# A change to a kernel

A Trainium2 kernel in raw Bass. Each change is traced through the code before it is run; then its result is given, and at the end why.

## The inputs

From the reference program:

~~~python
kernel_name = 'mk_sandwich_d2_jaxref_r8_966fe1'
~~~

The reference program's inputs, by name, type and shape:

~~~text
L0_attn_hidden_states: float32 [2, 512, 512]
L0_attn_W_in: float32 [2048, 512]
L0_attn_conv_w: float32 [1024, 4]
L0_attn_conv_b: float32 [1024]
L0_attn_W_x: float32 [64, 1024]
L0_attn_W_dt: float32 [1024, 32]
L0_attn_b_dt: float32 [1024]
L0_attn_A_log: float32 [1024, 16]
L0_attn_D: float32 [1024]
L0_attn_W_out: float32 [512, 1024]
L0_ffn_gate_qweight: int32 [64, 1376]
L0_ffn_gate_scales: float16 [4, 1376]
L0_ffn_gate_zeros: int32 [4, 172]
L0_ffn_up_qweight: int32 [64, 1376]
L0_ffn_up_scales: float16 [4, 1376]
L0_ffn_up_zeros: int32 [4, 172]
L0_ffn_down_qweight: int32 [172, 512]
L0_ffn_down_scales: float16 [11, 512]
L0_ffn_down_zeros: int32 [11, 64]
L1_attn_Wq: float32 [512, 16, 32]
L1_attn_bq: float32 [16, 32]
L1_attn_Wk: float32 [512, 16, 1]
L1_attn_bk: float32 [16, 1]
L1_attn_Wv: float32 [512, 16, 1]
L1_attn_bv: float32 [16, 1]
L1_ffn_gate_w: float32 [512, 8]
L1_ffn_up_w: float32 [512, 1024]
L1_ffn_down_w: float32 [1024, 512]
L1_ffn_fc1_w: float32 [512, 256]
L1_ffn_fc2_w: float32 [256, 512]
L1_ffn_expert_w: float32 [256, 256]
L1_ffn_ln_gamma: float32 [512]
L1_ffn_ln_beta: float32 [512]
~~~

## The kernel

This version passes the check below. Parts that the changes do not touch are left out, as marked.

~~~python
import numpy as np
import concourse.bass as bass
from concourse import mybir
from contextlib import ExitStack
F32 = mybir.dt.float32
F16 = mybir.dt.float16
F32R = mybir.dt.float32r
I32 = mybir.dt.int32
ALU = mybir.AluOpType
ACT = mybir.ActivationFunctionType
AX = mybir.AxisListType
P = 128
NB = 2
L = 512
NT = L // P
H = 512
KH = H // P
DIN = 1024
DC = DIN // P
NS = 16
R = 32
KCONV = 4
# ... lines 23 to 32 left out
DBS = 3
SG = 4
GN = NS // SG
QP = GN * KH // 2
NCH = NB * DC
NPAIR = NCH * QP
SZ = 2 * KH * P + H
SLOTS = 4
BIG = 1e30
TINY = 1e-20
EPS = 1e-5
# ... lines 44 to 49 stand in the diff
    c, q = divmod(i, QP)
    return q in POOL_C[0 if c in POOL_MORE else c % 2]
def dve_c(i):
# ... lines 53 to 60 stand in the diff
        (3, 3): [("x", 1, 5)], (4, 0): [("x", 1, 6), ("cv", 1, 5)], (4, 1): [("x", 1, 7), ("cv", 1, 6)],
        (4, 2): [("cv", 1, 7)], (5, 0): [("gate", 1, 0)], (5, 1): [("ssm", 1)], (5, 2): [("gate", 1, 1)],
        (5, 3): [("ms", 1)],
        (6, 2): [("gate", 1, 2)], (6, 3): [("gate", 1, 3)], (7, 1): [("gate", 1, 4)], (7, 2): [("gate", 1, 5)],
        (7, 3): [("gate", 1, 6)], (8, 0): [("gate", 1, 7)], (8, 1): [("out", 0, 0)], (8, 3): [("out", 0, 1)],
        (9, 1): [("out", 0, 2)], (9, 3): [("out", 0, 3)],
        (10, 1): [("ft", 0)], (10, 2): [("ft", 1)], (11, 1): [("w1", 0)], (11, 2): [("w1", 1)],
        (11, 3): [("wr", 0)], (12, 1): [("wr", 1)], (12, 2): [("wr", 2)], (12, 3): [("wr", 3)],
        (13, 0): [("tr", "ffn", 0, 0)], (13, 1): [("tr", "ffn", 0, 1)], (13, 3): [("tr", "ffn", 0, 2)],
        (14, 0): [("tr", "ffn", 0, 3)],
# ... lines 71 to 81 stand in the diff
    for cc in range(NCH):
        for s in range(GN):
            if item in side_work(cc, s):
                return cc * QP + 2 * s
# ... lines 86 to 93 stand in the diff
    items += [("out", 1, t) for t in range(NT)]
    for i in range(IC):
        items += [("g", 0, i), ("u", 0, i)]
        if i >= TURN_FIRST:
            items += [("tr", "ffn", 1, i - TURN_FIRST)]
    for i in range(IC):
        items += [("g", 1, i), ("u", 1, i)]
# ... lines 101 to 129 left out
def build(nc, x_in, ident_in, meanmat_in, shift_in, shifts_in, w_in, conv_in, par_in, alog_in, wx_in, wdt_in,
# ... lines 131 to 133 left out
    LN = ln_order()
    NG = len(LN)
    XN = {}
    for item in WORK:
# ... lines 138 to 143 left out
    with ExitStack() as ctx:
        def sem(name):
            return ctx.enter_context(nc.semaphore(name))
# ... lines 147 to 149 left out
        def at(name, kb, shape, dt=F32):
            return nc.alloc_sbuf_tensor_at(name, [P, *shape], dt, offset=base + int(kb * KB))
        x = at("x", 0, [NB * NT, H])
        ident = at("ident", 16, [P])
# ... lines 154 to 157 left out
        mv = at("mv", 17, [NG, NT, 2])
        std = at("std", 18, [NG, NT])
        rstd = at("rstd", 18.5, [NG, NT])
# ... lines 161 to 168 left out
        snmr = at("snmr", 26.96875, [NT])
# ... lines 170 to 177 left out
        wdt = at("wdt", 22, [DIN])
# ... lines 179 to 184 left out
        bc = at("bc", 59, [2 * GN, L])
        hc = at("hc", 75, [HCS, 2, L])
        rep_dt = at("rep_dt", 91, [2, KH, L])
        rep_du = at("rep_du", 107, [2, KH, L])
        u0 = at("u0", 123, [DC, L])
# ... lines 190 to 193 left out
        dbu = at("dbu", 171, [DBS, 2, L])
        al4 = at("al4", 171, [KH, DC, NS])
        am4 = at("am4", 173, [KH, DC, NS])
        du_t = at("du_t", 183, [L])
        sel = at("sel", 185, [P // SG, SG])
# ... lines 199 to 204 left out
        xn = at("xn", 195, [2, H])
        xs = [at(f"xs{n}", k, [L]) for n, k in enumerate([195, 197])]
        cdiag = [at(f"cdiag{n}", k, [KCONV, P]) for n, k in enumerate([185, 201])]
        ssm = at("ssm", 199, [L])
        sq = at("sq", 201, [L])
# ... lines 210 to 215 stand in the diff
        zs = at("zs", 81.5, [IPAD], F16)
        zo = at("zo", 84.25, [IPAD], F16)
        zdr = at("zdr", 87, [H // 8], I32)
# ... lines 219 to 280 left out
        psum = ctx.enter_context(nc.psum_tensor("psum", [P, 8, L], F32))
        Y_BANK, RING = 4, 5
        ld_xt = [sem(f"ld_xt{t}") for t in range(NT)]
        ld_x1 = sem("ld_x1")
        ld_ident = sem("ld_ident")
        ld_const = sem("ld_const")
        ld_conv = sem("ld_conv")
        ld_wxs = sem("ld_wxs")
        xh_ready = sem("xh_ready")
        xT_ready = sem("xT_ready")
# ... lines 291 to 297 stand in the diff
        ld_b = [[sem(f"ld_b{b}_{n}") for n in range(GN)] for b in range(NB)]
        ld_c = [[sem(f"ld_c{b}_{n}") for n in range(GN)] for b in range(NB)]
        ld_rdt = [sem(f"ld_rdt{n}") for n in range(2)]
# ... lines 301 to 312 left out
        work_ready = sem("work_ready")
# ... lines 314 to 327 left out
        sp_ready = sem("sp_ready")
        first_stats = sem("first_stats")
        first_std = sem("first_std")
        sel_ready = sem("sel_ready")
# ... lines 332 to 338 stand in the diff
        stk_ready = sem("stk_ready")
        gate_copied = [sem(f"gate_copied{b}") for b in range(NB)]
        eps_ready = sem("eps_ready")
        exp_done = sem("exp_done")
        bmul_done = sem("bmul_done")
# ... lines 344 to 353 left out
        snmr_ready = sem("snmr_ready")
# ... lines 355 to 390 left out
        def bank(item):
            return psum[:, RING + ring(item)[0], :]
        def taken_sem(item):
            return taken[ring(item)[0]]
        def wait_work(eng, item):
            eng.wait_ge(work_ready, WORK[item] + 1)
        def wait_taken(eng, item):
            eng.wait_ge(taken_sem(item), ring(item)[1] + 1)
# ... lines 399 to 404 left out
        def _(sp_):
            def load(dst, src, s):
                sp_.dma_start(dst, src).then_inc(s, 16)
            def spread(src, k):
                return src[k * P // KH:(k + 1) * P // KH, :].rearrange("d n -> d () n")\
                    .broadcast_to([P // SG, SG, src.shape[1]])
            for t in range(NT):
                load(x[:, t, :], x_in[t * P:(t + 1) * P, :], ld_xt[t])
# ... lines 413 to 424 stand in the diff
            load(zr[0:2 * KH, :], zgu_in, ld_z)
            load(zs[0:2 * KH, :], sgu_in, ld_z)
            load(zdr[0:IC, :], zd_in, ld_z)
            load(zds[0:IC, :], sd_in, ld_z)
            load(shifts[:], shifts_in, ld_z)
            for k in range(KH):
                load(al4[:, k].rearrange("p c n -> p (c n)"), spread(alog_in, k), ld_const)
# ... lines 432 to 438 left out
            def store_bc(b):
                sp_.wait_ge(ssmn_ready, b + 1)
                sp_.dma_start(bc_dram[b], ssmn[R:R + 2 * NS, :]).then_inc(bc_stored, 16)
                if b == 0:
                    sp_.wait_ge(z_done, 2)
                    gu = 2 * KH * P
                    for n, (of_gu, of_d) in enumerate([(zo, zdo), (zs, zds)]):
                        sp_.dma_start(c_dram[:, n, 0:gu].rearrange("i (r n) -> r i n", n=P),
                                      of_gu[0:2 * KH, :].rearrange("r (i n) -> r i n", n=P)).then_inc(z_stored, 16)
                        sp_.dma_start(c_dram[:, n, gu:], of_d[0:IC, :]).then_inc(z_stored, 16)
# ... lines 449 to 455 stand in the diff
                    wait_c(sp_, (DC - 1) * QP + 2 * n + 1)
                a = NS + SG * n
                load(bc[:, GN + n, :], bc_dram[b:b + 1, a:a + SG, :].broadcast_to([P // SG, SG, L]), ld_c[b][n])
            def store_rep(cc):
                sp_.wait_ge(dut_ready, 2 * cc - 1)
                sp_.dma_start(rep_dram[1, cc], du_t[:]).then_inc(rep_stored, 16)
                sp_.wait_ge(dut_ready, 2 * cc)
                sp_.dma_start(rep_dram[0, cc], dt_t[:]).then_inc(rep_stored, 16)
                sp_.wait_ge(rep_stored, 32 * cc)
            def load_rep(cc):
                if cc >= 2:
                    sp_.wait_ge(exp_done, (cc - 1) * QP)
# ... lines 468 to 474 stand in the diff
            for n in range(GN):
                load_b(0, n)
                load_c(0, n)
            for cc in range(1, DC):
                store_rep(cc)
                load_rep(cc)
                if cc == DC - 2:
                    wait_taken(sp_, ("x", 1, DC - 1))
# ... lines 483 to 504 left out
            wait_taken(sp_, ("gate", 1, DC - 1))
# ... lines 506 to 510 left out
            wait_taken(sp_, ("out", 0, NT - 1))
            sp_.wait_ge(z_stored, 64)
# ... lines 513 to 518 left out
            for h in range(KH):
                wait_taken(sp_, ("wr", h))
                sp_.dma_start(wr_dram[h * P:(h + 1) * P, :], wr_t[h][:]).then_inc(wr_stored, 16)
            sp_.wait_ge(wr_stored, 16 * KH)
            stage(1)
            sp_.wait_ge(y_taken, NCH)
            stage(2)
            def stage_again(i):
                sp_.wait_ge(wlo_gu, i - SLOTS + 1)
# ... lines 528 to 558 left out
        def _(pe):
            def start(item):
                used = ring(item)[1]
                if used:
                    pe.wait_ge(taken_sem(item), used)
# ... lines 564 to 588 left out
            def ssm_first(c):
                pe.wait_ge(u_ready, c + 1)
                last = pe.matmul(psum[0:2 * R, 0, :], wx[:, c, :], u0[:, c, :], start=(c == 0), stop=(c == DC - 1))
                if c == DC - 1:
                    last.then_inc(ssm_ready, 1)
# ... lines 594 to 598 left out
            def ms_part(b):
                item = ("ms", b)
                start(item)
                pe.wait_ge(sq_ready, b + 1)
                product(item, [(meanmat[0:2 * R, :], sq[0:2 * R, :])], rows=2 * R).then_inc(work_ready, 1)
            def dt_part(cc):
                item = ("dt", cc)
                b, c = divmod(cc, DC)
                pe.wait_ge(ssmn_ready, b + 1)
                start(item)
                product(item, [(wdt[0:2 * R + 1, c * P:(c + 1) * P], ssmn[0:2 * R + 1, :])]).then_inc(work_ready, 1)
            def gate_part(b, c):
                item = ("gate", b, c)
                start(item)
                product(item, [(w_g[:, k, c * P:(c + 1) * P], xT[:, k, :]) for k in range(KH)])\
                    .then_inc(work_ready, 1)
            def turn_fc1(k):
# ... lines 616 to 620 left out
                last.then_inc(work_ready, 1)
            def w1_part(m):
# ... lines 623 to 626 left out
                product(item, [(expw[:, k, m * P:(m + 1) * P], fc1t[:, k, :]) for k in range(LAT)])\
                    .then_inc(work_ready, 1)
            def wr_part(h):
# ... lines 630 to 633 left out
                product(item, [(w1t[:, m, h * P:(h + 1) * P], fc2w[:, m, :]) for m in range(LAT)])\
                    .then_inc(work_ready, 1)
# ... lines 636 to 643 left out
            def out_partial(t):
# ... lines 645 to 647 left out
                product(item, [(u0[:, c, t * P:(t + 1) * P], wout[:, c, :]) for c in range(PARTS)])\
                    .then_inc(work_ready, 1)
            def out_part(b, t):
                item = ("out", b, t)
                start(item)
                product(item, [(gated[b][:, c, t * P:(t + 1) * P], wout[:, c, :])
                               for c in range(PARTS * b, DC)])\
                    .then_inc(work_ready, 1)
            def qkv_part(b):
                pe.wait_ge(ld_att, 16 * 7)
                pe.wait_ge(wq_done, 2)
                for t in range(NT):
                    wait_taken(pe, ("tr", "att", b, t))
                start(("qkv", b))
                for t in range(NT):
# ... lines 663 to 679 stand in the diff
                    start(item)
                for k in range(2 * h, 2 * h + 2):
                    last = pe.matmul(bank(item), w_g[:, k, c * P:(c + 1) * P], xT[:, k, :], start=(k == 0),
                                     stop=(k == KH - 1))
                if h == 1:
# ... lines 685 to 717 stand in the diff
            for cc in range(NCH):
                b, c = divmod(cc, DC)
                for s in range(GN):
                    for item in side_work(cc, s):
                        if item[0] == "dt":
                            dt_part(item[1])
                        if item[0] == "tr":
# ... lines 725 to 733 left out
                        if item[0] == "x":
                            if item[2] == 0:
                                for t in range(NT):
                                    wait_taken(pe, ("tr", "ssm", 1, t))
# ... lines 738 to 766 left out
            pe.wait_ge(y_taken, NCH)
# ... lines 768 to 813 left out
            def w_halves(name, k, cols, v_hi, v_lo):
                _, w_hi, w_lo = moe_w[name]
# ... lines 816 to 901 left out
        def _(dve):
            n_chain = [0]
            def link(ins):
                n_chain[0] += 1
                ins.then_inc(dve_chain, 1)
                dve.wait_ge(dve_chain, n_chain[0])
            def stats(group, tiles):
                n = LN[group]
                for j, tile in enumerate(tiles):
                    last = dve.bn_stats(bst[:, j, :], tile)
                link(last)
                for j in range(len(tiles)):
                    last = dve.bn_aggr(mv[:, n, j, :], bst[:, j, :])
                last.then_inc(stats_ready, 1)
                dve.wait_ge(stats_ready, n + 1)
            def inv_std(group, tiles):
                n = LN[group]
                dve.wait_ge(std_ready, n + 1)
# ... lines 920 to 923 left out
            def x_tiles(b):
                return [x[:, b * NT + t, :] for t in range(NT)]
            def norm_tile(layer, b, t, dst):
                n = XN[(layer, b, t)]
                if n >= 2:
                    back = [k for k, v in XN.items() if v == n - 2][0]
                    wait_work(dve, ("tr",) + back)
                dve.tensor_scalar(dst[:, n % 2, :], x[:, b * NT + t, :], mean_of((layer, b), t),
                                  rstd_of((layer, b), t), ALU.subtract, ALU.mult).then_inc(xn_ready, 1)
            def conv(b, c):
                item = ("x", b, c)
                dve.wait_ge(conv_ready, b * DC + c + 1)
                a, src = u[b][:, c, :], bank(item)
                for j in range(1, KCONV):
# ... lines 938 to 940 left out
                    if j < KCONV - 1:
                        link(last)
                last.then_inc(taken_sem(item), 1)
# ... lines 944 to 946 left out
            def scan(i):
                two = slice(2 * (i % 2), 2 * (i % 2) + 2)
# ... lines 949 to 955 stand in the diff
                    .then_inc(scan_done, 1)
            def times_c(i):
                n = i % QP // 2
                two = slice(2 * (i % 2), 2 * (i % 2) + 2)
                dve.wait_ge(scan_done, i + 1)
                if i % (DC * QP) < QP:
                    dve.wait_ge(ld_c[i // (DC * QP)][n], 16)
# ... lines 963 to 966 left out
            def dt_sum(cc):
                item = ("dt", cc)
                dve.wait_ge(sp_ready, cc + 1)
                dve.scalar_tensor_tensor(dt_t[:], bank(item), 0.0, dt_t[:], ALU.max, ALU.add)\
                    .then_inc(taken_sem(item), 1)
# ... lines 972 to 977 left out
            def normed_ssm(b):
# ... lines 979 to 983 left out
                dve.nop().then_inc(taken_sem(item), 1)
# ... lines 985 to 989 left out
            def scaled(i):
# ... lines 991 to 994 left out
                dve.tensor_tensor(w32[i % SLOTS][:], z, sc, ALU.mult).then_inc(w32_done, 1)
# ... lines 996 to 1001 left out
            def low_turned(b, tiles=range(NT)):
                for t in tiles:
# ... lines 1004 to 1006 left out
                    dve.tensor_tensor(xf_lo[b][:, :, cols], bank(item).rearrange("p (k t) -> p k t", k=KH),
                                      xf_hi[b][:, :, cols], ALU.subtract).then_inc(taken_sem(item), 1)
            def low_moe(b):
                for t in range(NT):
# ... lines 1011 to 1013 left out
                    dve.tensor_tensor(xm_lo[b][:, :, cols], bank(item).rearrange("p (k t) -> p k t", k=KH),
                                      xm_hi[b][:, :, cols].bitcast(F32), ALU.subtract).then_inc(taken_sem(item), 1)
            dve.memset(epst[:, 0:1], EPS).then_inc(eps_ready, 1)
            dve.memset(epst[:, 1:2], EPS_RMS).then_inc(eps_ready, 1)
            def first_of(t):
                dve.wait_ge(ld_xt[t], 16)
                link(dve.bn_stats(bst[:, t, :], x[:, t, :]))
                dve.bn_aggr(mv[:, LN[("ssm", 0)], t, :], bst[:, t, :]).then_inc(first_stats, 1)
# ... lines 1022 to 1024 left out
                norm_tile("ssm", 0, t, xn)
# ... lines 1026 to 1033 left out
            for t in range(NT):
# ... lines 1035 to 1037 left out
                dve.tensor_tensor(xl[:, :, cols], bank(item).rearrange("p (k t) -> p k t", k=KH),
                                  xh[:, :, cols].bitcast(F32), ALU.subtract).then_inc(taken_sem(item), 1)
            dve.memset(ssmn[64:65, :], 1.0).then_inc(bias_ready, 1)
            dve.memset(wdt[R:2 * R, :], 0.0).then_inc(bias_ready, 1)
            dve.wait_ge(ld_ident, 16)
            link(dve.tensor_reduce(sel1[:], ident[:].rearrange("p (k d) -> p d k", k=KH), AX.X, ALU.add))
            dve.tensor_copy(sel[:], sel1[:].unsqueeze(2).broadcast_to([P, P // SG, SG])).then_inc(sel_ready, 1)
            dve.tensor_reduce(mask[:], ident[:].rearrange("p (d j) -> p j d", j=SG), AX.X, ALU.add)
            link(dve.tensor_reduce(stk[:], ident[:].rearrange("p (d j) -> p d j", j=SG), AX.X, ALU.add))
            def zero_points(words, rows, width, raw, done):
# ... lines 1048 to 1053 left out
                dve.tensor_scalar(done[0:rows, :], raw[0:rows, :], 1.0, None, ALU.add).then_inc(z_done, 1)
            def own_decay():
                flat = am4[:].rearrange("p k c n -> p (k c n)").rearrange("p (m j) -> p m j", j=SG)
                link(dve.tensor_tensor(flat,
                                       al4[:].rearrange("p k c n -> p (k c n)").rearrange("p (m j) -> p m j", j=SG),
                                       mask[:].unsqueeze(1).broadcast_to([P, KH * DC * GN, SG]), ALU.mult))
                dve.tensor_reduce(aneg[:].rearrange("p k c g -> p (k c g)"), flat, AX.X, ALU.add)\
                    .then_inc(stk_ready, 1)
            for c in range(DC):
                if c == 0:
                    dve.wait_ge(ld_conv, 16 * 2)
                conv(0, c)
# ... lines 1066 to 1074 stand in the diff
            link(dve.tensor_copy(ssm[0:64, :], psum[0:64, 0, :]))
            zero_points(zdr, IC, H, zdi, zdo)
# ... lines 1077 to 1101 stand in the diff
                scan(i)
                if not on_pool(i):
# ... lines 1104 to 1110 stand in the diff
                for t in range(NT):
                    if i == pair_of(("tr", "ffn", 0, t)) + 3:
                        low_turned(0, [t])
            unpack(0)
            take_y(NCH - 1)
            def ffn_times(b, i):
# ... lines 1117 to 1121 left out
                dve.tensor_tensor(it[:, k % 2, :], sg[:, k % 2, :], bank(("u", b, i)), ALU.mult)\
                    .then_inc(taken_sem(("u", b, i)), 1)
# ... lines 1124 to 1131 left out
            def ffn_stats16(b):
# ... lines 1133 to 1141 left out
                dve.tensor_scalar(ve16[:, b, :, 0], m16[:, b, :, 1], EPS16, None, ALU.add).then_inc(stats_ready, 1)
# ... lines 1143 to 1152 left out
            def att_scores(b):
                item = ("qkv", b)
                wait_work(dve, item)
                dve.tensor_tensor(qkv[:], bank(item)[:, 0:NT * QKV].rearrange("p (a b) -> p a b", a=NT),
                                  bqkv[:].unsqueeze(1).broadcast_to([P, NT, QKV]), ALU.add)\
                    .then_inc(taken_sem(item), 1)
# ... lines 1159 to 1360 left out
        def _(act):
            n_chain = [0]
            def link(ins):
                n_chain[0] += 1
                ins.then_inc(act_chain, 1)
                act.wait_ge(act_chain, n_chain[0])
            def root(group, tiles):
                n = LN[group]
                act.wait_ge(stats_ready, n + 1)
                link(act.activation(std[:, n, 0:tiles], mv[:, n, 0:tiles, 1], ACT.Ln, bias=epst[:, 0:1]))
                act.activation(rstd[:, n, 0:tiles], std[:, n, 0:tiles], ACT.Exp, scale=-0.5)\
                    .then_inc(std_ready, 1)
# ... lines 1373 to 1380 left out
            def keep_gate(b, c):
                item = ("gate", b, c)
                wait_work(act, item)
                act.copy(gated[b][:, c, :], bank(item)).then_inc(taken_sem(item), 1)
            def silu_gates(b, h):
                part = slice(4 * h, 4 * h + 4)
                for c in range(4 * h, 4 * h + 4):
                    wait_taken(act, ("gate", b, c))
                act.activation(gated[b][:, part, :], gated[b][:, part, :], ACT.Silu).then_inc(gate_done, 1)
            def silu_u(h):
                part = slice(4 * h, 4 * h + 4)
                for c in range(4 * h, 4 * h + 4):
                    wait_taken(act, ("x", 1, c))
                act.activation(u1[:, part, :], u1[:, part, :], ACT.Silu).then_inc(u_ready, 1)
            def conv_tap(b, c):
                item = ("x", b, c)
                wait_work(act, item)
                act.activation(u[b][:, c, :], bank(item), ACT.Identity, bias=par[:, 0, c:c + 1],
                               scale=convw[:, c, KCONV - 1:KCONV]).then_inc(conv_ready, 1)
            def take_x(c):
                item = ("x", 1, c)
                wait_work(act, item)
                act.copy(xs[c % 2][:], bank(item)).then_inc(xs_ready, 1)
# ... lines 1404 to 1410 left out
            def take_conv(c):
                item = ("x", 1, c)
                act.wait_ge(cv_ready, c + 1)
                act.activation(u1[:, c, :], bank(item), ACT.Identity, bias=par[:, 0, c:c + 1])\
                    .then_inc(taken_sem(item), 1)
            def conv_silu(c):
                wait_taken(act, ("x", 0, c))
                act.activation(u0[:, c, :], u0[:, c, :], ACT.Silu).then_inc(u_ready, 1)
            def square(b):
                if b == 0:
                    act.wait_ge(ssm_ready, 1)
                    act.activation(sq[0:64, :], psum[0:64, 0, :], ACT.Square).then_inc(sq_ready, 1)
                else:
                    item = ("ssm", 1)
                    wait_work(act, item)
                    act.copy(ssm[0:64, :], bank(item)[0:64, :]).then_inc(sq_taken, 1)
                    act.activation(sq[0:64, :], bank(item)[0:64, :], ACT.Square).then_inc(sq_ready, 1)
                    act.wait_ge(sq_ready, 2)
                    act.wait_ge(sq_taken, 1)
                    act.nop().then_inc(taken_sem(item), 1)
            def inv_rms(b):
                item = ("ms", b)
                wait_work(act, item)
                link(act.activation(rr[0:64, :], bank(item)[0:64, :], ACT.Ln, bias=epst[0:64, 1:2]))
                act.activation(bank(item)[0:64, :], rr[0:64, :], ACT.Exp, scale=-0.5).then_inc(rr_ready, 1)
# ... lines 1436 to 1444 stand in the diff
            def sp_exp(cc):
                link(act.activation(dt_t[:], dt_t[:], ACT.Exp, scale=-1.0))
            def sp_log(cc):
                act.activation(dt_t[:], dt_t[:], ACT.Ln, bias=1.0).then_inc(sp_ready, 1)
# ... lines 1449 to 1459 left out
            def decay(i):
                cc, q = divmod(i, QP)
                c, n = cc % DC, q // 2
                free_pair(i)
                if i == 0:
# ... lines 1465 to 1471 stand in the diff
                    k = 2 * (q % 2) + e
                    last = act.activation(psum[:, 2 * (i % 2) + e, :], rep_dt[:, cc % 2, k, :], ACT.Exp,
                                          scale=aneg[:, k, c, n:n + 1])
                last.then_inc(exp_done, 1)
            def take_out(t):
                item = ("out", 0, t)
                wait_work(act, item)
                act.activation(obuf[0][:, t, :], bank(item), ACT.Identity, accum_out=asum[:, t:t + 1])\
                    .then_inc(taken_sem(item), 1)
            def take_partial(t):
                item = ("part", t)
                wait_work(act, item)
                act.copy(obuf[1][:, t, :], bank(item)).then_inc(taken_sem(item), 1)
            def norm_ssm(t):
                n = XN[("ssm", 1, t)]
                back = [k for k, v in XN.items() if v == n - 2][0]
                wait_work(act, ("tr",) + back)
                act.wait_ge(snmr_ready, 1)
                act.activation(xn[:, n % 2, :], x[:, NT + t, :], ACT.Identity, bias=snmr[:, t:t + 1],
                               scale=rstd[:, LN[("ssm", 1)], t:t + 1]).then_inc(xn_ready, 1)
# ... lines 1492 to 1502 left out
            def own_root(group, dst, done):
# ... lines 1504 to 1506 left out
                act.activation(rstd[:, n, 0:NT], std[:, n, 0:NT], ACT.Exp, scale=-0.5).then_inc(std_ready, 1)
# ... lines 1508 to 1510 left out
                ins.then_inc(done, 1)
            def norm_ffn(t):
                n = XN[("ffn", 0, t)]
                back = [k for k, v in XN.items() if v == n - 2][0]
                wait_work(act, ("tr",) + back)
                act.wait_ge(fnmr_ready, 1)
                act.activation(xn[:, n % 2, :], x[:, t, :], ACT.Identity, bias=fnmr[:, t:t + 1],
                               scale=rstd[:, LN[("ffn", 0)], t:t + 1]).then_inc(xn_ready, 1)
            def norm_out(b, t):
                act.wait_ge(nmr_ready, b + 1)
                act.activation(obuf[b][:, t, :], obuf[b][:, t, :], ACT.Identity, bias=(nmr1 if b else nmr)[:, t:t + 1],
                               scale=rstd[:, LN[("out", b)], t:t + 1]).then_inc(on_ready, 1)
            def norm_ffn_last(t):
                act.wait_ge(fnmr_ready, 2)
                act.activation(obuf[1][:, t, :], x[:, NT + t, :], ACT.Identity, bias=fnmr1[:, t:t + 1],
                               scale=rstd[:, LN[("ffn", 1)], t:t + 1]).then_inc(xn_ready, 1)
# ... lines 1527 to 1532 left out
            act.preload_act_table_set(LOG_EXP)
            act.wait_ge(eps_ready, 2)
            def high_x(t):
                item = ("tr", "ssm", 0, t)
                wait_work(act, item)
# ... lines 1538 to 1544 stand in the diff
                act.wait_ge(first_stats, t + 1)
                link(act.activation(std[:, n, t:t + 1], mv[:, n, t, 1:2], ACT.Ln, bias=epst[:, 0:1]))
                act.activation(rstd[:, n, t:t + 1], std[:, n, t:t + 1], ACT.Exp, scale=-0.5).then_inc(first_std, 1)
            first_root(0)
            first_root(1)
            first_root(2)
# ... lines 1551 to 1589 stand in the diff
                wait_work(act, item)
                act.copy(fc1t[:, k, :], bank(item)).then_inc(taken_sem(item), 1)
            def take_w1(m):
# ... lines 1593 to 1595 left out
                act.copy(w1t[:, m, :], bank(item)).then_inc(taken_sem(item), 1)
            def take_wr(h):
# ... lines 1598 to 1612 stand in the diff
                        sp_exp(cc + 2)
                    if q == 5 + late:
                        sp_log(cc + 2)
                for t in range(NT):
                    if i == pair_of(("tr", "ssm", 1, t)) + 3:
# ... lines 1618 to 1624 stand in the diff
                    if i == pair_of(("tr", "ffn", 0, t)) + 3:
                        high_turned(0, [t])
                    if i == pair_of(("part", t)) + 4:
                        take_partial(t)
                for k in range(LAT):
                    if i == pair_of(("ft", k)) + 3:
# ... lines 1631 to 1708 left out
            def high_moe_chunk(load_no, n, name, k):
                act.wait_ge(ld_moe[load_no], 16)
                w, w_hi, _ = moe_w[name]
# ... lines 1712 to 1800 left out
            def h2_high(b, i):
# ... lines 1802 to 1805 left out
                act.copy(h2_high_of(b, i), h2[:, k % 2, :]).then_inc(h2hi_done, 1)
            for b in range(NB):
                wait_work(act, ("lt", b))
                act.copy(lt[0:NE, :], bank(("lt", b))[0:NE, :]).then_inc(taken_sem(("lt", b)), 1)
                for t in range(NT):
                    item = ("routed", b, t)
                    wait_work(act, item)
                    act.copy(rt[b][:, t, :], bank(item)).then_inc(taken_sem(item), 1)
# ... lines 1814 to 1846 left out
        def _(pool):
            def dt_times_u(cc):
                b, c = divmod(cc, DC)
                wait_taken(pool, ("dt", cc))
                pool.wait_ge(rep_stored, 32 * (cc - 1))
                pool.tensor_tensor(du_t[:], dt_t[:], u[b][:, c, :], ALU.mult).then_inc(dut_ready, 1)
                pool.wait_ge(dut_ready, 2 * cc - 1)
                pool.memset(dt_t[:, 0:1], BIG).then_inc(dut_ready, 1)
            def times_b(i):
                cc, q = divmod(i, QP)
# ... lines 1857 to 1864 stand in the diff
                    pool.wait_ge(ld_b[cc // DC][n], 16)
                pool.tensor_tensor(dbu[:, i % DBS], rep_du[:, cc % 2, k:k + 2, :],
                                   bc[:, n, :].unsqueeze(1).broadcast_to([P, 2, L]), ALU.mult).then_inc(bmul_done, 1)
            def times_c(i):
                n = i % QP // 2
                pool.wait_ge(scan_done, i + 1)
                if i % (DC * QP) < QP:
                    pool.wait_ge(ld_c[i // (DC * QP)][n], 16)
                pool.tensor_tensor(hc[:, i % HCS], hc[:, i % HCS],
                                   bc[:, GN + n, :].unsqueeze(1).broadcast_to([P, 2, L]), ALU.mult)\
# ... lines 1875 to 1877 left out
                pool.tensor_tensor(wxl[:, c], w_x[:, :, c * P:(c + 1) * P], wxh[:, c].bitcast(F32), ALU.subtract)\
                    .then_inc(wx_lo, 1)
# ... lines 1880 to 1889 stand in the diff
                if on_pool(i):
# ... lines 1891 to 1898 stand in the diff
                        pool.wait_ge(on_ready, t + 1)
                        pool.tensor_tensor(x[:, t, :], x[:, t, :], obuf[0][:, t, :], ALU.add).then_inc(out_done, 1)
            for t in range(NT):
                pool.wait_ge(on_ready, NT + t + 1)
                pool.tensor_tensor(x[:, NT + t, :], x[:, NT + t, :], obuf[1][:, t, :], ALU.add).then_inc(out_done, 1)
# ... lines 1904 to 1908 left out
            def add_out(b, tiles):
                for t in tiles:
                    k = b * NT + t
                    pool.wait_ge(yn_done, k + 1)
                    pool.tensor_tensor(x[:, k, :], x[:, k, :], rt[b][:, t, :], ALU.add).then_inc(x_done, 1)
# ... lines 1914 to 2005 left out
~~~

## The check

Each version is built for the chip and then run in the instruction-level simulator with its race detector on. The run must end, and the outputs must be finite and agree with the reference within bounds. A version can fail by a data race, a semaphore race, a deadlock, NaN or inf, wrong values, a read of memory that it has not written, or a refusal by the build. The simulator fills memory that was never written with NaN and refuses most reads of bytes that still belong to an earlier tile.

## Change 1, to the kernel above

~~~diff
--- before.py
+++ after.py
@@ -44,6 +44,7 @@
 EPS16 = float(np.float16(1e-5))
 EPS_RMS = 1e-6
 LOG_EXP = "natural_log_exp_and_others"
+SILU = "silu_and_others"
 POOL_C = ((1, 4, 6), (2, 5))
 POOL_MORE = (0, 1, DC + 2)
 def on_pool(i):
@@ -53,8 +54,8 @@
     return sum(not on_pool(j) for j in range(i + 1))
 def pool_c(i):
     return sum(on_pool(j) for j in range(i + 1))
-SIDE = {(0, 1): [("gate", 0, 4)], (0, 2): [("gate", 0, 5)], (0, 3): [("gate", 0, 6)],
-        (1, 1): [("gate", 0, 7)], (1, 2): [("tr", "ssm", 1, 0), ("tr", "ssm", 1, 1)],
+SIDE = {(0, 1): [("gate", 0, 3)], (0, 2): [("gate", 0, 4)], (0, 3): [("gate", 0, 5)],
+        (1, 0): [("gate", 0, 6)], (1, 1): [("gate", 0, 7)], (1, 2): [("tr", "ssm", 1, 0), ("tr", "ssm", 1, 1)],
         (1, 3): [("tr", "ssm", 1, 2), ("tr", "ssm", 1, 3)], (2, 0): [("x", 1, 0)],
         (2, 1): [("x", 1, 1), ("cv", 1, 0)], (2, 2): [("cv", 1, 1)], (2, 3): [("x", 1, 2)],
         (3, 0): [("x", 1, 3), ("cv", 1, 2)], (3, 1): [("x", 1, 4), ("cv", 1, 3)], (3, 2): [("cv", 1, 4)],
@@ -71,11 +72,12 @@
         (14, 1): [("part", 0)], (14, 2): [("part", 1)], (14, 3): [("part", 2)], (15, 1): [("part", 3)]}
 PARTS = DC - 2
 TURN_FIRST = IC - NT
-GATES_FIRST = 4
-DT_LATE = DC - 2
+GATES_FIRST = 3
+SSM_EARLY = 3
+DT_LATE = {0: 2, DC - 2: 1}
 def side_work(cc, s):
     items = []
-    if cc + 2 < NCH and s == (1 if cc == DT_LATE else 0):
+    if cc + 2 < NCH and s == DT_LATE.get(cc, 0):
         items += [("dt", cc + 2)]
     return items + SIDE.get((cc, s), [])
 def pair_of(item):
@@ -86,8 +88,8 @@
     return None
 def pe_order():
     items = [("tr", "ssm", 0, t) for t in range(NT)] + [("x", 0, c) for c in range(DC)]
-    items += [("ms", 0), ("gate", 0, 0), ("dt", 0), ("dt", 1), ("gate", 0, 1)]
-    items += [("gate", 0, c) for c in range(2, GATES_FIRST)]
+    items += [("ms", 0), ("gate", 0, 0), ("dt", 0)] + [("spread", k) for k in range(1, KH)]
+    items += [("gate", 0, c) for c in range(1, GATES_FIRST)]
     for cc in range(NCH):
         for s in range(GN):
             items += [item for item in side_work(cc, s) if item[0] != "cv"]
@@ -210,6 +212,8 @@
         rr = at("rr", 201, [L])
         ssmn = at("ssmn", 203, [L])
         dt_t = at("dt_t", 205, [L])
+        dt1_log = at("dt1_log", 201, [L])
+        dt1_pos = at("dt1_pos", 195, [L])
         obuf = [at("obuf0", 195, [NT, H]), at("obuf1", 141, [NT, H])]
         zr = at("zr", 75, [IPAD // 8], I32)
         zi = at("zi", 76, [IPAD], I32)
@@ -291,7 +295,7 @@
         wx_hi = sem("wx_hi")
         wx_lo = sem("wx_lo")
         ld_z = sem("ld_z")
-        ld_wx = [sem(f"ld_wx{h}") for h in range(2)]
+        ld_wx = [sem(f"ld_wx{h}") for h in range(4)]
         ld_wg = sem("ld_wg")
         ld_ssmw = sem("ld_ssmw")
         ld_wout = sem("ld_wout")
@@ -332,7 +336,10 @@
         du0_ready = sem("du0_ready")
         spread_done = sem("spread_done")
         spread_dt = [sem(f"spread_dt{h}") for h in range(2)]
-        spread_du = [sem(f"spread_du{h}") for h in range(2)]
+        first_dbu = sem("first_dbu")
+        dt1_ready = sem("dt1_ready")
+        dt1_taken = sem("dt1_taken")
+        dt1_sum = sem("dt1_sum")
         reset_done = sem("reset_done")
         dut_ready = sem("dut_ready")
         bias_ready = sem("bias_ready")
@@ -413,12 +420,14 @@
                 if t == 0:
                     load(ident[:], ident_in, ld_ident)
             def load_wx(h):
-                part = slice(h * DIN // 2, (h + 1) * DIN // 2)
+                part = slice(h * DIN // 4, (h + 1) * DIN // 4)
                 load(w_x[:, :, part], w_in[:, part].rearrange("(k p) n -> p k n", p=P), ld_wx[h])
             load_wx(0)
+            load_wx(1)
             load(convw[:], conv_in.rearrange("p (c k) -> p c k", c=DC), ld_conv)
             load(par[:], par_in.rearrange("p (c k) -> p c k", c=3), ld_conv)
-            load_wx(1)
+            load_wx(2)
+            load_wx(3)
             load(wx[:], wx_in.rearrange("p (c k) -> p c k", c=DC), ld_wxs)
             load(meanmat[0:64, :], meanmat_in, ld_const)
             load(shift[:], shift_in, ld_const)
@@ -449,7 +458,7 @@
                 sp_.wait_ge(bc_stored, 16 * (b + 1))
             def load_b(b, n):
                 if b:
-                    sp_.wait_ge(bmul_done, (DC - 1) * QP + 2 * n + 2)
+                    sp_.wait_ge(bmul_done, (DC - 1) * QP + 2 * n + 1)
                 load(bc[:, n, :], bc_dram[b:b + 1, SG * n:SG * (n + 1), :].broadcast_to([P // SG, SG, L]), ld_b[b][n])
             def load_c(b, n):
                 if b:
@@ -468,7 +477,7 @@
                 for k in range(KH):
                     load(rep_dt[:, cc % 2, k, :], spread(rep_dram[0, cc], k), ld_rdt[cc % 2])
                 if cc >= 2:
-                    sp_.wait_ge(bmul_done, (cc - 1) * QP)
+                    sp_.wait_ge(bmul_done, (cc - 1) * QP - 1)
                 for k in range(KH):
                     load(rep_du[:, cc % 2, k, :], spread(rep_dram[1, cc], k), ld_rdu[cc % 2])
             store_bc(0)
@@ -663,17 +672,30 @@
                     last = product(("qkv", b), [(xTa[b][:, k, t * P:(t + 1) * P], wqkv[:, k, :]) for k in range(KH)],
                                    cols=slice(t * QKV, (t + 1) * QKV))
                 last.then_inc(work_ready, 1)
+            def keep_clock(n):
+                for _ in range(n):
+                    pe.matmul(psum[:, 0, 0:P], ident[:], ident[:], start=True, stop=True)
             pe.wait_ge(ld_ident, 16)
+            keep_clock(12)
             for t in range(NT):
                 turn("ssm", 0, t, xn)
+                keep_clock(3 if t < NT - 1 else 8)
             for t in range(NT):
                 wait_taken(pe, ("tr", "ssm", 0, t))
-            def spread_half(src, h):
+            def spread_one(src, k, out):
+                rows = slice(k * P // KH, (k + 1) * P // KH)
+                return pe.matmul(out, sel[rows].rearrange("p d j -> p (d j)"), src[rows, :], start=True, stop=True)
+            def spread_dt_half(h):
                 for k in range(2 * h, 2 * h + 2):
-                    rows = slice(k * P // KH, (k + 1) * P // KH)
-                    last = pe.matmul(psum[:, k, :], sel[rows].rearrange("p d j -> p (d j)"), src[rows, :],
-                                     start=True, stop=True)
+                    last = spread_one(dt_t, k, psum[:, k, :])
                 last.then_inc(spread_done, 1)
+            def spread_du(k):
+                item = ("spread", k)
+                start(item)
+                spread_one(du_t, k, bank(item)).then_inc(work_ready, 1)
+            def dt_second():
+                pe.matmul(psum[:, KH - 1, :], wdt[0:2 * R + 1, P:2 * P], ssmn[0:2 * R + 1, :], start=True, stop=True)\
+                    .then_inc(dt1_ready, 1)
             def gate_half(b, c, h):
                 item = ("gate", b, c)
                 if h == 0:
@@ -685,33 +707,32 @@
                     last.then_inc(work_ready, 1)
             for c in range(DC):
                 x_part(0, c)
-                if c == 2:
+                if c == DC - 1 - SSM_EARLY:
                     pe.wait_ge(ld_wxs, 16)
-                if c >= 2:
-                    ssm_first(c - 2)
-            ssm_first(DC - 2)
+                if DC - 1 - SSM_EARLY <= c < DC - 1:
+                    ssm_first(c - DC + 1 + SSM_EARLY)
+            for c in range(SSM_EARLY, DC):
+                ssm_first(c)
+            pe.wait_ge(ld_const, 16 * 6)
+            ms_part(0)
             pe.wait_ge(ld_wg, 16)
             pe.wait_ge(xT_ready, 1)
             gate_half(0, 0, 0)
-            ssm_first(DC - 1)
-            pe.wait_ge(ld_const, 16 * 6)
-            ms_part(0)
             gate_half(0, 0, 1)
             pe.wait_ge(bias_ready, 2)
             pe.wait_ge(ld_ssmw, 16 * (1 + DC))
             dt_part(0)
-            dt_part(1)
-            gate_half(0, 1, 0)
+            dt_second()
             pe.wait_ge(sel_ready, 1)
             wait_taken(pe, ("dt", 0))
-            spread_half(dt_t, 0)
-            spread_half(dt_t, 1)
+            spread_dt_half(0)
             pe.wait_ge(du0_ready, 1)
-            for h in range(2):
-                pe.wait_ge(spread_dt[h], 2)
-                spread_half(du_t, h)
-            gate_half(0, 1, 1)
-            for c in range(2, GATES_FIRST):
+            spread_one(du_t, 0, psum[:, Y_BANK, :])
+            for k in range(1, KH):
+                spread_du(k)
+            pe.wait_ge(dt1_taken, 1)
+            spread_dt_half(1)
+            for c in range(1, GATES_FIRST):
                 gate_part(0, c)
             def y_rows(k):
                 return psum[k * P // KH:(k + 1) * P // KH, Y_BANK, :]
@@ -949,7 +970,10 @@
                 a = psum[:, two, :].rearrange("p e t -> p (e t)")
                 h = hc[:, i % HCS].rearrange("p e t -> p (e t)") if on_pool(i) else a
                 dve.wait_ge(exp_done, i + 1)
-                dve.wait_ge(bmul_done, i + 1)
+                if i:
+                    dve.wait_ge(bmul_done, i)
+                else:
+                    dve.wait_ge(first_dbu, 1)
                 if on_pool(i):
                     free_hc(i)
                 dve.tensor_tensor_scan(h, a, dbu[:, i % DBS].rearrange("p e t -> p (e t)"), 0.0, ALU.mult, ALU.add)\
@@ -1066,9 +1090,6 @@
                 if c == 3:
                     dve.wait_ge(ld_const, 16 * 6)
                     own_decay()
-                if c == 5:
-                    dve.wait_ge(ld_x1, 16)
-                    stats(("ssm", 1), x_tiles(1))
             dve.wait_ge(ld_z, 16 * 5)
             zero_points(zr, 2 * KH, IPAD, zi, zo)
             dve.wait_ge(sq_ready, 1)
@@ -1077,25 +1098,26 @@
             normed_ssm(0)
             dve.wait_ge(a_ready, 1)
             dve.tensor_scalar(aneg[:], aneg[:], -1.0, -TINY, ALU.mult, ALU.min).then_inc(a_ready, 1)
-            inv_std(("ssm", 1), NT)
-            n = LN[("ssm", 1)]
-            dve.scalar_tensor_tensor(snmr[:], mv[:, n, :, 0], -1.0, rstd[:, n, :], ALU.mult, ALU.mult)\
-                .then_inc(snmr_ready, 1)
-            norm_tile("ssm", 1, 0, xn)
-            norm_tile("ssm", 1, 1, xn)
+            dve.wait_ge(ld_x1, 16)
+            stats(("ssm", 1), x_tiles(1))
             dt_sum(0)
             wait_taken(dve, ("dt", 0))
             dve.tensor_tensor(du_t[:], dt_t[:], u0[:, 0, :], ALU.mult).then_inc(du0_ready, 1)
-            for n, (dst, done) in enumerate([(rep_dt, spread_dt), (rep_du, spread_du)]):
-                for h in range(2):
-                    dve.wait_ge(spread_done, 2 * n + h + 1)
-                    dve.tensor_copy(dst[:, 0, 2 * h, :], psum[:, 2 * h, :]).then_inc(done[h], 1)
-            dt_sum(1)
-            wait_taken(dve, ("dt", 1))
-            dve.wait_ge(spread_done, 4)
-            dve.tensor_tensor(du_t[:], dt_t[:], u0[:, 1, :], ALU.mult).then_inc(dut_ready, 1)
-            dve.wait_ge(dut_ready, 1)
-            dve.memset(dt_t[:, 0:1], BIG).then_inc(dut_ready, 1)
+            dve.wait_ge(spread_done, 1)
+            dve.tensor_copy(rep_dt[:, 0, 1, 1:], psum[:, 1, 1:]).then_inc(spread_dt[0], 1)
+            wait_work(dve, ("spread", 1))
+            dve.wait_ge(ld_b[0][0], 16)
+            dve.tensor_tensor(dbu[:, 0], psum[:, Y_BANK:Y_BANK + 2, :],
+                              bc[:, 0, :].unsqueeze(1).broadcast_to([P, 2, L]), ALU.mult).then_inc(first_dbu, 1)
+            def second_steps():
+                dve.wait_ge(sp_ready, 2)
+                dve.wait_ge(spread_done, 2)
+                dve.tensor_tensor(dt_t[:], dt1_log[:], dt1_pos[:], ALU.add).then_inc(dt1_sum, 1)
+                dve.wait_ge(dt1_sum, 1)
+                wait_work(dve, ("spread", KH - 1))
+                dve.tensor_tensor(du_t[:], dt_t[:], u0[:, 1, :], ALU.mult).then_inc(dut_ready, 1)
+                dve.wait_ge(dut_ready, 1)
+                dve.memset(dt_t[:, 0:1], BIG).then_inc(dut_ready, 1)
             dve.wait_ge(z_stored, 64)
             for i in range(NPAIR):
                 cc, q = divmod(i, QP)
@@ -1104,7 +1126,14 @@
                     times_c(i)
                 if cc and q == 1:
                     take_y(cc - 1)
-                if cc + 2 < NCH and q == (6 if cc == DT_LATE else 5):
+                if i == 2:
+                    second_steps()
+                if i == QP + 1:
+                    inv_std(("ssm", 1), NT)
+                    n = LN[("ssm", 1)]
+                    dve.scalar_tensor_tensor(snmr[:], mv[:, n, :, 0], -1.0, rstd[:, n, :], ALU.mult, ALU.mult)\
+                        .then_inc(snmr_ready, 1)
+                if cc + 2 < NCH and q == 5 + DT_LATE.get(cc, 0):
                     dt_sum(cc + 2)
                 if i == pair_of(("ms", 1)) + 2:
                     normed_ssm(1)
@@ -1436,9 +1465,6 @@
             def sp_abs(cc):
                 item = ("dt", cc)
                 wait_work(act, item)
-                if cc == 1:
-                    act.wait_ge(spread_done, 2)
-                    act.wait_ge(du0_ready, 1)
                 if cc > 1:
                     act.wait_ge(rep_stored, 32 * (cc - 1))
                 link(act.activation(dt_t[:], bank(item), ACT.Abs))
@@ -1465,7 +1491,6 @@
                     act.wait_ge(reset_done, 1)
                 if i < 2:
                     act.wait_ge(spread_dt[i], 2)
-                    act.wait_ge(spread_du[i], 2)
                 if cc and q == 0:
                     act.wait_ge(ld_rdt[cc % 2], 16 * KH * ((cc + 1) // 2))
                 for e in range(2):
@@ -1538,7 +1563,7 @@
                 act.copy(xh[:, :, t * P:(t + 1) * P], bank(item).rearrange("p (k t) -> p k t", k=KH))\
                     .then_inc(xh_ready, 1)
             def high_wx(c):
-                act.wait_ge(ld_wx[c // 4], 16)
+                act.wait_ge(ld_wx[c // 2], 16)
                 act.copy(wxh[:, c], w_x[:, :, c * P:(c + 1) * P]).then_inc(wx_hi, 1)
             def first_root(t):
                 n = LN[("ssm", 0)]
@@ -1551,39 +1576,41 @@
             high_x(0)
             first_root(3)
             high_x(1)
+            high_wx(0)
             high_x(2)
-            high_wx(0)
             high_x(3)
             high_wx(1)
             high_wx(2)
+            high_wx(3)
+            act.preload_act_table_set(SILU)
             act.wait_ge(ld_conv, 16 * 2)
             conv_tap(0, 0)
             for c in range(DC):
                 if c + 1 < DC:
                     conv_tap(0, c + 1)
                 conv_silu(c)
-                if c + 3 < DC:
-                    high_wx(c + 3)
+                if c + 4 < DC:
+                    high_wx(c + 4)
+            act.preload_act_table_set(LOG_EXP)
             square(0)
-            act.preload_act_table_set(LOG_EXP)
             inv_rms(0)
             act.wait_ge(stk_ready, 1)
             act.activation(aneg[:], aneg[:], ACT.Exp).then_inc(a_ready, 1)
             d_matrix(0)
-            root(("ssm", 1), NT)
             keep_gate(0, 0)
             sp_abs(0)
             sp_exp(0)
             sp_log(0)
-            for h in range(2):
-                act.wait_ge(spread_done, h + 1)
-                act.copy(rep_dt[:, 0, 2 * h + 1, :], psum[:, 2 * h + 1, :]).then_inc(spread_dt[h], 1)
-            sp_abs(1)
-            sp_exp(1)
-            for h in range(2):
-                act.wait_ge(spread_done, h + 3)
-                act.copy(rep_du[:, 0, 2 * h + 1, :], psum[:, 2 * h + 1, :]).then_inc(spread_du[h], 1)
-            sp_log(1)
+            act.wait_ge(dt1_ready, 1)
+            link(act.activation(dt1_log[:], psum[:, KH - 1, :], ACT.Abs))
+            act.activation(dt1_pos[:], psum[:, KH - 1, :], ACT.Relu).then_inc(dt1_taken, 1)
+            def spread_dt_copy(k):
+                act.wait_ge(spread_done, k // 2 + 1)
+                act.copy(rep_dt[:, 0, k, 1:], psum[:, k, 1:]).then_inc(spread_dt[k // 2], 1)
+            def spread_du_copy(k):
+                item = ("spread", k)
+                wait_work(act, item)
+                act.copy(rep_du[:, 0, k, :], bank(item)).then_inc(taken_sem(item), 1)
             act.wait_ge(a_ready, 2)
             def take_fc1t(k):
                 item = ("ft", k)
@@ -1598,15 +1625,31 @@
                 item = ("wr", h)
                 wait_work(act, item)
                 act.copy(wr_t[h][:], bank(item)).then_inc(taken_sem(item), 1)
+            spread_dt_copy(0)
+            decay(0)
+            spread_du_copy(2)
+            spread_du_copy(3)
+            spread_dt_copy(2)
+            spread_dt_copy(3)
+            decay(1)
+            act.copy(rep_du[:, 0, 0, :], psum[:, Y_BANK, :])
+            act.wait_ge(first_dbu, 1)
+            spread_du_copy(1)
             for i in range(NPAIR):
                 cc, q = divmod(i, QP)
-                decay(i)
-                if i in (1, 2, 3):
-                    keep_gate(0, i)
+                if i >= 2:
+                    decay(i)
+                if i == 2:
+                    link(act.activation(dt1_log[:], dt1_log[:], ACT.Exp, scale=-1.0))
+                    act.activation(dt1_log[:], dt1_log[:], ACT.Ln, bias=1.0).then_inc(sp_ready, 1)
+                if 3 <= i < 2 + GATES_FIRST:
+                    keep_gate(0, i - 2)
+                if i == 6:
+                    root(("ssm", 1), NT)
                 if q == 4 and cc + 1 < NCH:
                     d_matrix(cc + 1)
                 if cc + 2 < NCH:
-                    late = cc == DT_LATE
+                    late = DT_LATE.get(cc, 0)
                     if q == 3 + late:
                         sp_abs(cc + 2)
                     if q == 4 + late:
@@ -1618,7 +1661,7 @@
                         take_turned("ssm", 1, t, xT)
                     if i == pair_of(("out", 0, t)) + 4:
                         take_out(t)
-                    if t >= 2 and i == pair_of(("tr", "ssm", 1, 0)) + 3:
+                    if i == pair_of(("tr", "ssm", 1, 0)) + (3 if t >= 2 else -2):
                         norm_ssm(t)
                     if i == pair_of(("tr", "ffn", 0, t)) - 1:
                         norm_ffn(t)
@@ -1857,8 +1900,12 @@
                 n, k = q // 2, 2 * (q % 2)
                 if i >= DBS:
                     pool.wait_ge(scan_done, i - DBS + 1)
-                if i < 2:
-                    pool.wait_ge(spread_du[i], 2)
+                if i == 1:
+                    pool.wait_ge(ld_b[0][0], 16)
+                    wait_taken(pool, ("spread", 2))
+                    wait_taken(pool, ("spread", 3))
+                if i == 2:
+                    wait_taken(pool, ("spread", 1))
                 if cc and q == 0:
                     pool.wait_ge(ld_rdu[cc % 2], 16 * KH * ((cc + 1) // 2))
                 if cc % DC == 0 and q % 2 == 0:
@@ -1880,10 +1927,9 @@
             for t in range(NT):
                 wait_taken(pool, ("tr", "ssm", 0, t))
             pool.tensor_tensor(xT[:], xh[:].bitcast(F32), xl[:].bitcast(F32), ALU.add).then_inc(xT_ready, 1)
-            for h in range(2):
-                pool.wait_ge(spread_dt[h], 2)
+            wait_work(pool, ("x", 0, DC - 1))
             pool.memset(rep_dt[:, 0, :, 0:1], BIG).then_inc(reset_done, 1)
-            for i in range(DBS):
+            for i in range(1, DBS):
                 times_b(i)
             for i in range(NPAIR):
                 cc, q = divmod(i, QP)
@@ -1891,8 +1937,8 @@
                     times_c(i)
                 if i + DBS < NPAIR:
                     times_b(i + DBS)
-                if cc + 2 < NCH and q == (7 if cc == DT_LATE else 6):
-                    dt_times_u(cc + 2)
+                if i - 6 - DT_LATE.get((i - 6) // QP, 0) in range(0, NPAIR - 2 * QP, QP):
+                    dt_times_u((i - 6) // QP + 2)
                 if i in (pair_of(("out", 0, NT - 1)) + 9, pair_of(("out", 0, NT - 1)) + 11):
                     first = i - pair_of(("out", 0, NT - 1)) - 9
                     for t in range(first, first + 2):
~~~

### Trace

Step 1. Hunks in order.
- `SIDE`, `GATES_FIRST`, `DT_LATE`, `pe_order`: ring banks 5-7 get ("spread",1..3); ("dt",1) leaves the ring.
- `dt1_log` at 201 KB and `dt1_pos` at 195 KB; new semaphores; `ld_wx` has four.
- SP: quarter loads; `bmul_done` thresholds fall by one.
- PE: `keep_clock` in bank 0, `ssm_first` order, `dt_second` in bank 3, du spread 0 in bank 4.
- DVE: ssm-1 statistics move, pair 0's B product reads PSUM, `second_steps` at i=2.
- ACT: table preloads, spread copies, decay 0 and 1 before the loop, `norm_ssm` for tiles 0 and 1.
- Pool: `times_b` starts at 1; the `dt_times_u` trigger changes.

Step 2. Does the ring put spread 1 beside `Y_BANK`? `pe_order` has 4 tr, 8 x, ms, gate, dt, so spread 1 is entry 15. With three banks in rotation, 15 mod 3 = 0, bank 5; spreads 2 and 3 take 6 and 7. `ring` itself is not printed; the rotation is inferred from `RING = 5` and eight banks. `psum[:, Y_BANK:Y_BANK + 2, :]` then covers du rows 0 and 1. The other input is SBUF `bc`, so there is one PSUM tensor input, legal on Vector.

Step 3. `bmul_done` now equals i after Pool's `times_b(i)`. `scan(i)` waits for i, and scan(0) for `first_dbu`. `load_b` for n=0 waits 56+1=57, pair 57's product. `load_rep(2)` waits 7, pair 7's product; `load_rep(15)` waits 111, pair 111's. All are exact.

Step 4. Is the `dt_times_u` expression right? cc=0: i=8 gives 8-6-2=0, so dt_times_u(2). cc=1: i=14 gives 8, dt 3. cc=6: i=55 gives 49-1=48, dt 8. The last, cc=13, gives i=110, dt 15. `dt_sum(2)` is at q=7 and ACT's abs, exp, log at i=5, 6, 7, so the order fits.

Step 5. Second steps. PE writes bank 3 (`dt_second`); ACT waits `dt1_ready`, reads it by a linked Abs and then a Relu that increments `dt1_taken`. PE waits for that before `spread_dt_half(1)` overwrites bank 3. DVE waits `sp_ready` 2 for dt1_log and `spread_done` 2, which follows `dt1_taken`, for dt1_pos. The same wait shows PE's last read of dt_t complete, and `("spread", 3)` covers du_t. `sp_ready` goes 1, 2 (i=2), 3 (dt 2), as `dt_sum` expects.

Step 6. Aliases. dt1_pos covers xn[0], last read by tr ssm 0 2, which ACT waited for in `high_x`. It is overwritten by `norm_ssm(0)` at i = 12-2 = 10, after `snmr_ready`, itself issued by DVE after `dve.wait_ge(dt1_sum, 1)`. dt1_log covers sq and rr: PE's read of sq precedes the ms work that ACT awaited, and rr is ACT's own, last read before the linked `sp_abs(0)` and `sp_exp(0)` that ACT waited for. dbu[0] covers al4/am4, finished before `stk_ready` and `a_ready`.

Step 7. Can the moved ssm-1 statistics deadlock? Root is on ACT at i=6, inv_std on DVE at i=9, `norm_ssm(0)` on ACT at i=10. DVE at 9 needs decay(9), already issued; PE needs xn at pair 12. No cycle appears. `sp_abs(2)` at i=5 needs rep_stored 32, which follows `second_steps` at i=2, also forward.

Step 8. `ssm_first`: x_part 4, 5, 6 carry columns 0, 1, 2, then 3 to 7 follow, each once and in order, so start at 0 and stop at 7 hold. `keep_clock` uses bank 0 before the first of them.

Step 9. rep_dt: DVE copies bank 1 while ACT copies bank 0, then 2 and 3. Different banks; Pool's memset has column 0 and the copies `1:`, disjoint. `decay(0)` waits `reset_done` and two increments of spread_dt[0]; `decay(1)` has both increments from ACT. What lived under rep_dt before is in lines left out.

Step 10. Bank 4. PE writes it with `spread_one(du_t, 0, psum[:, Y_BANK, :])`. Two engines read it:
DVE: `wait_work(dve, ("spread", 1))`, `dve.wait_ge(ld_b[0][0], 16)`, then the tensor_tensor over banks 4 and 5, incrementing `first_dbu`.
ACT: after decay(1), `act.copy(rep_du[:, 0, 0, :], psum[:, Y_BANK, :])`, and only then `act.wait_ge(first_dbu, 1)`.
What orders these reads? ACT's earlier waits reach DVE only up to its bank 1 copy (spread_dt[0]), which precedes the product. DVE's waits concern PE's work and a DMA; neither involves ACT's copy. In the printed lines `first_dbu` is the only edge between the pair, and it stands behind the copy. Of ACT's two copies from banks 4 and 5, it protects only `spread_du_copy(1)` on bank 5. If `ld_b` lands while ACT is near its copy, both engines read bank 4, all quadrants, together.
The Trainium skill's PSUM page says that ScalarE and VectorE reads of one bank and quadrant collide too, reads against reads included, with wrong data returned. The surrounding code orders such pairs: `dve.wait_ge(sq_ready, 1)` stands before DVE's read of bank 0, and `conv_ready` before the conv reads. Here nothing does.

Step 11. PE's later write of y into bank 4: gate (0,1) is entry 18, bank 5, and its start waits for spread 1 taken, an ACT increment behind both the bank 4 copy and `first_dbu`. That write is ordered; the fault in step 10 remains alone. Pool's `times_b(2)` gets rep_du rows 0 and 1 through `wait_taken(("spread", 1))`, the ACT copy of row 0 being earlier in a strict FIFO.

Step 12. Counts, aliases and waits elsewhere close. The one open place is the unordered DVE and ACT pair on bank 4. The forecast is a PSUM bank conflict reported there; the doubt is whether the detector counts two reads.

Verdict before the run: it fails with a data race (chance of passing: 27 in 100).

### Result

The version failed with a data race.

~~~text
PsumBankConflict: PSUM bank conflict (core 0): Activation READ(psum) and the earlier DVE READ(psum) both use PSUM bank 4, partitions 0-31, and nothing orders them: the earlier instruction is DVE instruction #71 and engine Activation is only synchronized with DVE instructions through #70.
Prior Instruction I-3498 : DVE TensorTensor wait:S[ld_b0_0]>=16 out=[dt.float32@dbu_89_set:[[3072, 128], [1, 1024]]] in=[dt.float32@psum_set+2048:[[4096, 128], [1, 1024]], dt.float32@bc_82_set:[[4096, 128], [0, 2], [1, 512]]] op=AluOpType.mult  update:S[first_dbu]++1
Current Instruction I-5203 : ACT TensorCopy out=[dt.float32@rep_du_85_set:[[4096, 128], [1, 512]]] in=[dt.float32@psum_set+2048:[[4096, 128], [1, 512]]] 
~~~

## Trying a fix

Step 10 found this. DVE #71, I-3498, is the product that increments `first_dbu`; ACT's I-5203 is the copy into `rep_du[:, 0, 0, :]`. Both read bank 4, while ACT knows DVE only through #70. The existing `first_dbu` wait must precede that copy.

~~~diff
--- before.py
+++ after.py
@@ -1633,6 +1633,6 @@
             spread_dt_copy(3)
             decay(1)
+            act.wait_ge(first_dbu, 1)
             act.copy(rep_du[:, 0, 0, :], psum[:, Y_BANK, :])
-            act.wait_ge(first_dbu, 1)
             spread_du_copy(1)
             for i in range(NPAIR):
~~~

With the wait first, the DVE product ends before ACT reads bank 4 or bank 5. No count changes. DVE's product needs spread 1, the B load and its own earlier work, none of which waits for this ACT copy, so no cycle appears. The remaining risk is a second fault hidden behind the first, such as an alias of `rep_dt` or `dt1_log` in left-out lines; it weighs moderately. Chance of passing: 82 in 100.

The patched version passed the check.

The run confirms that the wait placed before the copy orders the two bank 4 reads, and that no second fault of the kinds the check reports lay behind the first; the patched version was not run on a chip. The patch cures the fault. It gives up only the overlap of ACT's copy of row 0 with DVE's product, and every part of the change stays.

## Why change 1 failed

The deciding rule is in the message and in the Trainium skill's PSUM page: two engines may not read one bank and quadrant at the same time. Before the change each spread bank had one reader, DVE for `2 * h` and ACT for `2 * h + 1`, so no such edge was needed. A chip would be harmed whenever the two reads overlap; how often they would overlap here was not measured.

The trace in hindsight. Step 10 decided it, and the message and the patched version's pass bear it out. Recounted: spread 1 is entry 15, gate (0,1) entry 18, the `bmul_done` thresholds are 57, 7 and 111, and the `dt_times_u` trips named fall at i = 8, 14, 55 and 110. Step 12's doubt, whether the detector counts two reads, is settled: it does. Step 2's bank numbers rested on an inferred `ring`; the operand at `psum_set+2048`, 1024 elements long, confirms that the product spans two banks from bank 4, not the ring's rotation. Step 9 left open what lay under `rep_dt`; the patched version has those lines unchanged, and the check raised nothing there.

To carry over. When a change lets a second engine read a PSUM bank directly, check that the semaphore edge between the two readers stands before the later read, not merely near it, because accesses by two engines to one bank and quadrant conflict when nothing orders them, two reads included.
